# A change to a kernel

A Trainium2 kernel in raw Bass. Each change is traced through the code before it is run; then its result is given, and at the end why.

## The inputs

The reference program's inputs, by name, type and shape:

~~~text
x: float32 [16, 224, 512]
ctx_1024: float32 [16, 750, 512]
ctxb_2048x32: float32 [16, 750, 32]
g_xattn: float32 [1]
g_ffn: float32 [1]
L0_xattn_Wq: float32 [512, 512]
L0_xattn_bq: float32 [512]
L0_xattn_Wk: float32 [512, 512]
L0_xattn_bk: float32 [512]
L0_xattn_Wv: float32 [512, 512]
L0_xattn_bv: float32 [512]
L0_xattn_Wo: float32 [512, 512]
L0_xattn_bo: float32 [512]
L0_ffn_router_w: float32 [512, 16]
L0_ffn_wg_r: float32 [16, 512, 128]
L0_ffn_wu_r: float32 [16, 512, 128]
L0_ffn_wd_r: float32 [16, 128, 512]
L0_ffn_wg_s: float32 [2, 512, 256]
L0_ffn_wu_s: float32 [2, 512, 256]
L0_ffn_wd_s: float32 [2, 256, 512]
~~~

## The kernel

This version passes the check below. Parts that the changes do not touch are left out, as marked.

~~~python
from contextlib import ExitStack
import concourse.bass as bass
from concourse import mybir
F32 = mybir.dt.float32
F32R = mybir.dt.float32r
I32 = mybir.dt.int32
U32 = mybir.dt.uint32
ACT = mybir.ActivationFunctionType
ALU = mybir.AluOpType
AX = mybir.AxisListType
P = 128
B, L, D = 16, 224, 512
S, NF = 750, 32
H, DH = 16, 32
DC = D // P
HC = H // DC
QT, QW = 2, L // 2
KT, KW = 6, S // 6
T = B * L
EPS = 1e-5
THRESHOLD = 0.1
GATE_LOW = 0.1
SCORE_SCALE = float(DH) ** -0.5
HALF_N = (512, S - 512)
HALF_K = (376, S - 376)
XT0, XT1, Q0, Q1, K0, V0 = 0, 1, 2, 3, 4, 12
ITEMS = 18
SPLITS = 10
def attention_phase(nc, x, ctx_t, ctxb, g_xattn, wq, bq, wk, bk, wv, bv, wo, bo, x1):
    q_dram = nc.dram_tensor("q_parts", (B, DC, HC, 2, DH, L), F32, kind="Internal").ap()
    energy_dram = nc.dram_tensor("energy", (B, S), F32, kind="Internal").ap()
    gate_dram = nc.dram_tensor("gate", (B, S), F32, kind="Internal").ap()
    es = ExitStack()
    with es:
        def sb(name, shape, dt=F32):
            return es.enter_context(nc.sbuf_tensor(name, shape, dt))
        def ps(name, shape):
            return es.enter_context(nc.psum_tensor(name, shape, F32))
        def sem(name):
            return es.enter_context(nc.semaphore(name))
# ... lines 41 to 58 left out
        probs_t = sb("probs_t", [P, HC, KT, L])
# ... lines 60 to 122 left out
        maxed = [sem(f"maxed{t}") for t in range(QT)]
        exped = [sem(f"exped{t}") for t in range(QT)]
        flipped = sem("flipped")
        copied_act = sem("copied_act")
        copied_dve = sem("copied_dve")
        rec_done = sem("rec_done")
        rec_x_done = sem("rec_x_done")
        pv_done = sem("pv_done")
        normed = sem("normed")
        out_done = sem("out_done")
        res_ready = sem("res_ready")
        res_done = sem("res_done")
        PRE = {"exped": 1, "flipped": 4, "pv_done": 1, "normed": 1, "rec_x_done": 1,
               "proj_read": 1, "lo_done": 1, "res_done": 2, "x1_stored": 16}
        K_SET, Q_SET = 16 * 4 * HC, 16 * 2
        def by_vector(h, p):
            return p == 1 and h % HC != HC - 1
        ACT_CHUNK, DVE_CHUNK = 3 * HC - (HC - 1), HC - 1
        def copied_before(h, p, vector):
            return sum(by_vector(i, j) == vector for i in range(h + 1) for j in range(3) if (i, j) <= (h, p))
        TABS = 16 * 9
        BATCH_LINKS = 6 + 2 * DC
        flat_t = probs_t[:, :, :, :].rearrange("p a b c -> p (a b c)")
        wv_tmp = probs[:, :, :, :].rearrange("p a b c -> p (a b c)")[:, 0:DC * D].rearrange("p (c n) -> p c n", c=DC)
        block = es.enter_context(nc.Block())
        @block.sync
        def _(sp):
# ... lines 150 to 152 left out
            def at_batch(first, each, n):
                value = first + each * n
                return value if isinstance(n, int) else sp.snap(sp.to_reg(value))
            def load_raw(n, d):
                sp.dma_start(ctx_raw[:, d % 2, :],
                             ctx_t[bass.ds(n, 1), :, d, :].rearrange("a p s -> p (a s)")).then_inc(raw_in[d % 2], 16)
            def load_x(n):
                sp.dma_start(x_in[:, :, :],
                             x[bass.ds(n, 1), :, :].rearrange("a (t p) d -> p (a t) d", p=QW)).then_inc(x_loaded, 16)
            def load_gate(n):
                sp.dma_start(gate_b[:, :], gate_dram[bass.ds(n, 1), :].broadcast_to([P, S])).then_inc(gate_loaded, 16)
            def store_q(n):
                sp.wait_ge(lo_done, PRE["lo_done"] + n * SPLITS + 2)
                for c in range(DC):
                    for part, q_sb in enumerate((q_hi, q_lo)):
                        sp.dma_start(q_dram[bass.ds(n, 1), c, :, part, :, :].rearrange("a j p q -> (a j) p q"),
                                     q_sb[:, c, :].bitcast(F32)).then_inc(q_stored, 16)
            def stack(n, c, heads_done=None):
                ring = c % 2
                split = at_batch(PRE["lo_done"] + 4 + 2 * c, SPLITS, n)
                stored = at_batch(16 * 2 * DC, 16 * 2 * DC, n)
                if heads_done is not None:
# ... lines 175 to 178 left out
                for j in range(HC):
                    for row in range(4):
                        k_sb = k_hi if row < 2 else k_lo
                        sp.dma_start(k_stack[row * DH:(row + 1) * DH, ring * HC + j, :].bitcast(F32),
                                     k_sb[j * DH:(j + 1) * DH, c, :].bitcast(F32)).then_inc(k_stacked[ring], 16)
# ... lines 184 to 213 left out
            def batch(b, last):
                n = b + 1
                if not last:
                    sp.wait_ge(proj_done, b * ITEMS + XT1 + 1)
                    load_x(n)
                    for d in (0, 1):
                        sp.wait_ge(ctx_lo_done, b * DC + d + 3)
                        load_raw(n, d)
                    sp.wait_ge(proj_read, PRE["proj_read"] + b * ITEMS + V0)
                    load_gate(n)
                sp.wait_ge(x1_stored, PRE["x1_stored"] + b * 16)
                sp.dma_start(x_res[:, :, :], x[bass.ds(b, 1), :, :].rearrange("a (t p) d -> p (a t) d", p=QW))\
                    .then_inc(res_loaded, 16)
                stack(b, 2, at_batch(HC, H, b))
                if not last:
                    for d in (2, 3):
                        sp.wait_ge(ctx_lo_done, n * DC + d - 1)
                        load_raw(n, d)
                stack(b, 3, at_batch(2 * HC, H, b))
                if not last:
                    store_q(n)
                    for c in range(2):
                        stack(n, c, at_batch((c + 3) * HC, H, b))
                sp.wait_ge(res_done, PRE["res_done"] + b * QT + QT)
                sp.dma_start(x1[bass.ds(b * L, L), :].rearrange("(t p) d -> p t d", p=QW), x_res[:, :, :])\
                    .then_inc(x1_stored, 16)
            with sp.Fori(0, B - 1) as b:
                batch(b, False)
            batch(B - 1, True)
            sp.wait_ge(x1_stored, PRE["x1_stored"] + B * 16)
        @block.gpsimd
        def _(pool):
# ... lines 246 to 252 left out
            def remainder(lo, full, hi):
                return nc.gpsimd.tensor_tensor(lo, full, hi.bitcast(F32), ALU.subtract)
            def norm_power(n):
                pool.wait_ge(var_ready, n + 1)
                nc.gpsimd.tensor_tensor(rstd0[:, :], var_eps[:, :], minus_half[0:QW, :], ALU.pow).then_inc(rstd0_ready, 1)
            def ctx_remainder(n, d):
                pool.wait_ge(ctx_hi_done, n * DC + d + 1)
                remainder(ctx_lo[:, d, :], ctx_raw[:, d % 2, :], ctx_hi[:, d, :]).then_inc(ctx_lo_done, 1)
            def split_remainder(n, i):
                pool.wait_ge(hi_done, n * SPLITS + i + 1)
                if i < 2:
                    remainder(q_lo[:, 2 * i:2 * i + 2, :].rearrange("p c q -> p (c q)"), fresh[:, :],
                              q_hi[:, 2 * i:2 * i + 2, :].rearrange("p c q -> p (c q)")).then_inc(lo_done, 1)
                else:
                    c, half = divmod(i - 2, 2)
                    at, w = half * HALF_K[0], HALF_K[half]
                    remainder(k_lo[:, c, at:at + w], fresh[:, 0:w], k_hi[:, c, at:at + w]).then_inc(lo_done, 1)
            def spread_reciprocals(b, c):
                pool.wait_ge(rec_done, b * DC + c + 1)
                pool.wait_ge(pv_done, PRE["pv_done"] + b * DC + c)
                nc.gpsimd.tensor_tensor(rec_x[:, :, :].rearrange("p t (h w) -> p (t h) w", w=DH),
                                        rec[:, :, :].rearrange("p t h -> p (t h)").unsqueeze(2).broadcast_to([QW, QT * HC, DH]),
                                        zero[0:QW, :].unsqueeze(2).broadcast_to([QW, QT * HC, DH]), ALU.add)\
                    .then_inc(rec_x_done, 1)
# ... lines 277 to 281 left out
            for d in range(DC):
                ctx_remainder(0, d)
            for i in range(SPLITS):
                split_remainder(0, i)
            def batch(b, last):
                n = b + 1
                if not last:
                    norm_power(n)
                pool.wait_ge(res_loaded, b * 16 + 16)
                pool.wait_ge(bo_ready, 1)
                nc.gpsimd.tensor_tensor(x_res[:, :, :], x_res[:, :, :],
                                        bo_t[0:QW, :].unsqueeze(1).broadcast_to([QW, QT, D]), ALU.add).then_inc(res_ready, 1)
                spread_reciprocals(b, 0)
                if not last:
                    for d in range(DC):
                        ctx_remainder(n, d)
                    split_remainder(n, 0)
                    split_remainder(n, 1)
                spread_reciprocals(b, 1)
                if not last:
                    for i in range(2, 6):
                        split_remainder(n, i)
                spread_reciprocals(b, 2)
                if not last:
                    for i in range(6, SPLITS):
                        split_remainder(n, i)
                spread_reciprocals(b, 3)
            with pool.Fori(0, B - 1) as b:
                batch(b, False)
            batch(B - 1, True)
        @block.scalar
        def _(act):
            act.wait_ge(tabs_in, TABS)
            act.activation(tanh_g[:, :], g_col[:, :], ACT.Tanh).then_inc(tanh_ready, 1)
            def exponentials(b, h):
                for t in range(QT):
                    act.wait_ge(maxed[t], b * H + h + 1)
                    act.wait_ge(flipped, PRE["flipped"] + b * 3 * H + 3 * (h - 1))
                    act.activation(probs[0:QW, h % 2, t, :], score[t][0:QW, 0:S], ACT.Exp,
                                   bias=neg_max[:, h % 2, t:t + 1], accum_out=row_sum[:, t, h:h + 1]).then_inc(exped[t], 1)
            def copy_flipped(b, h):
                for p in range(3):
                    if not by_vector(h, p):
                        act.wait_ge(flipped, PRE["flipped"] + b * 3 * H + 3 * h + p + 1)
                        act.activation(probs_t[0:KW, h % HC, 2 * p:2 * p + 2, :].rearrange("k a q -> k (a q)"),
                                       flip[(3 * h + p) % 2][0:KW, 0:2 * L], ACT.Relu).then_inc(copied_act, 1)
            def copy_values(n, kt):
                act.wait_ge(proj_done, n * ITEMS + V0 + kt + 1)
                act.activation(v_sb[0:KW, kt, :], proj[0:KW, :], ACT.Copy).then_inc(proj_read, 1)
            def split_high(n, i, first):
                act.wait_ge(proj_read, PRE["proj_read"] + n * ITEMS + Q0 + i + 1)
                if i < 2:
                    if not first:
                        act.wait_ge(q_stored, n * 16 * 2 * DC)
                    act.activation(q_hi[:, 2 * i:2 * i + 2, :].rearrange("p c q -> p (c q)"), fresh[:, :], ACT.Copy)\
                        .then_inc(hi_done, 1)
                else:
                    c, half = divmod(i - 2, 2)
                    at, w = half * HALF_K[0], HALF_K[half]
                    if not first:
                        act.wait_ge(k_stacked[c % 2], K_SET * (2 * n + c // 2 - 1))
                    act.activation(k_hi[:, c, at:at + w], fresh[:, 0:w], ACT.Copy).then_inc(hi_done, 1)
            for i in range(SPLITS):
                split_high(0, i, True)
            copy_values(0, 0)
            copy_values(0, 1)
            def batch(b, last):
                n = b + 1
                for h in range(H):
                    exponentials(b, h)
                    if h < KT - 2:
                        copy_values(b, h + 2)
                    if not last and h >= 6:
                        split_high(n, h - 6, False)
                    if h:
                        copy_flipped(b, h - 1)
                copy_flipped(b, H - 1)
                if not last:
                    copy_values(n, 0)
                    copy_values(n, 1)
            with act.Fori(0, B - 1) as b:
                batch(b, False)
            batch(B - 1, True)
        @block.vector
        def _(dve):
            links = [0]
            def link(ins, base=0):
                links[0] += 1
                ins.then_inc(dve_chain, 1)
                dve.wait_ge(dve_chain, base + links[0])
            free = {"exped": exped, "flipped": [flipped], "pv_done": [pv_done], "normed": [normed],
                    "rec_x_done": [rec_x_done], "proj_read": [proj_read], "lo_done": [lo_done],
                    "res_done": [res_done], "x1_stored": [x1_stored]}
            given = [(s, PRE[name]) for name, sems in free.items() for s in sems]
            for i, (s, count) in enumerate(given):
                nc.vector.memset(token[:, i:i + 1], 0.0).then_inc(s, count)
# ... lines 378 to 384 left out
            def norm_statistics(n, base):
                dve.wait_ge(x_loaded, n * 16 + 16)
                nc.vector.bn_stats(stats[:, 0, :], x_in[:, 0, :])
                link(nc.vector.bn_stats(stats[:, 1, :], x_in[:, 1, :]), base)
                nc.vector.memset(token[:, 15:16], 0.0)
                nc.vector.bn_aggr(moments[:, 0, :], stats[:, 0, :])
                link(nc.vector.bn_aggr(moments[:, 1, :], stats[:, 1, :]), base)
                nc.vector.tensor_scalar(var_eps[:, :], moments[:, :, 1], EPS, None, ALU.add).then_inc(var_ready, 1)
            def normalize(n, base):
                dve.wait_ge(rstd0_ready, n + 1)
                link(nc.vector.tensor_tensor(newton[:, :], rstd0[:, :], rstd0[:, :], ALU.mult), base)
                link(nc.vector.tensor_tensor(newton[:, :], newton[:, :], var_eps[:, :], ALU.mult), base)
                link(nc.vector.tensor_scalar(newton[:, :], newton[:, :], -0.5, 1.5, ALU.mult, ALU.add), base)
                link(nc.vector.tensor_tensor(rstd[:, :], rstd0[:, :], newton[:, :], ALU.mult), base)
                for t in range(QT):
                    nc.vector.tensor_scalar(x_in[:, t, :], x_in[:, t, :], moments[:, t, 0:1], rstd[:, t:t + 1],
                                            ALU.subtract, ALU.mult).then_inc(xn_ready, 1)
            def ctx_high(n, d, first):
                ring = d % 2
                dve.wait_ge(raw_in[ring], 16 * (2 * n + d // 2 + 1))
                if not first:
                    dve.wait_ge(proj_done, n * ITEMS)
                nc.vector.tensor_copy(ctx_hi[:, d, :], ctx_raw[:, ring, :]).then_inc(ctx_hi_done, 1)
            def copy_xt(n, t):
                dve.wait_ge(proj_done, n * ITEMS + XT0 + t + 1)
                nc.vector.tensor_copy(xn_t[:, :, t * QW:(t + 1) * QW],
                                      proj[:, 0:DC * QW].rearrange("p (c q) -> p c q", c=DC)).then_inc(proj_read, 1)
            def read_split(n, i):
                dve.wait_ge(proj_done, n * ITEMS + Q0 + i + 1)
                dve.wait_ge(lo_done, PRE["lo_done"] + n * SPLITS + i)
                if i < 2:
                    for k in range(2):
                        c = 2 * i + k
                        ins = nc.vector.tensor_scalar(fresh[:, k * L:(k + 1) * L], proj[:, k * L:(k + 1) * L],
                                                      bq_col[:, c:c + 1], None, ALU.add)
                    ins.then_inc(proj_read, 1)
                else:
                    c, half = divmod(i - 2, 2)
                    at, w = half * HALF_K[0], HALF_K[half]
                    if i == 2:
                        dve.wait_ge(gate_loaded, n * 16 + 16)
                    nc.vector.scalar_tensor_tensor(fresh[:, 0:w], proj[:, 0:w], bk_col[:, c:c + 1],
                                                   gate_b[:, at:at + w], ALU.add, ALU.mult).then_inc(proj_read, 1)
            def maxima(b, h):
                for t in range(QT):
                    dve.wait_ge(scored[t], b * H + h + 1)
                    nc.vector.tensor_reduce(neg_max[:, h % 2, t:t + 1], score[t][0:QW, 0:S], axis=AX.X, op=ALU.max,
                                            negate=True).then_inc(maxed[t], 1)
            def copy_flipped(b, h):
                for p in range(3):
                    if by_vector(h, p):
                        dve.wait_ge(flipped, PRE["flipped"] + b * 3 * H + 3 * h + p + 1)
                        nc.vector.tensor_scalar(probs_t[0:KW, h % HC, 2 * p:2 * p + 2, :].rearrange("k a q -> k (a q)"),
                                                flip[(3 * h + p) % 2][0:KW, 0:2 * L], 0.0, None, ALU.max)\
                            .then_inc(copied_dve, 1)
            def reciprocals(b, c, base):
                for t in range(QT):
                    dve.wait_ge(exped[t], PRE["exped"] + b * H + (c + 1) * HC)
                dve.wait_ge(rec_x_done, PRE["rec_x_done"] + b * DC + c)
                link(nc.vector.reciprocal(rec[:, :, :], row_sum[:, :, c * HC:(c + 1) * HC]), base)
                nc.vector.tensor_scalar(rec[:, :, :], rec[:, :, :], 0.0, None, ALU.max).then_inc(rec_done, 1)
            def normalize_output(b, c, base):
                dve.wait_ge(pv_done, PRE["pv_done"] + b * DC + c + 1)
                link(nc.vector.tensor_copy(rec_b[:, :], pv[:, L:2 * L]), base)
                nc.vector.tensor_tensor(out_t[:, c, :], pv[:, 0:L], rec_b[:, :], ALU.mult).then_inc(normed, 1)
# ... lines 450 to 460 left out
                ctx_high(0, d, True)
            dve.wait_ge(bvwo_done, 1)
            dve.wait_ge(tanh_ready, 1)
            link(nc.vector.tensor_tensor(bo_t[:, :], pv[:, :], bo_t[:, :], ALU.add))
            nc.vector.tensor_scalar(bo_t[:, :], bo_t[:, :], tanh_g[:, :], None, ALU.mult).then_inc(bo_ready, 1)
            for t in range(QT):
                copy_xt(0, t)
            for i in range(SPLITS):
                read_split(0, i)
            setup_links = links[0]
            def batch(b, last):
                n = b + 1
                base = setup_links + b * BATCH_LINKS
                links[0] = 0
                for h in range(H):
                    maxima(b, h)
                    if h and h % HC == 0:
                        reciprocals(b, h // HC - 1, base)
                    if not last:
                        if h == 0:
                            norm_statistics(n, base)
                        if h == 2:
                            normalize(n, base)
                        if 4 <= h < 8:
                            ctx_high(n, h - 4, False)
                        if 4 <= h < 6:
                            copy_xt(n, h - 4)
                        if h >= 6:
                            read_split(n, h - 6)
                    if h > HC and h % HC == 1:
                        normalize_output(b, h // HC - 1, base)
                    if h:
                        copy_flipped(b, h - 1)
                reciprocals(b, DC - 1, base)
                copy_flipped(b, H - 1)
                normalize_output(b, DC - 1, base)
                dve.wait_ge(res_ready, b + 1)
                for t in range(QT):
                    dve.wait_ge(out_done, b * QT + t + 1)
                    nc.vector.scalar_tensor_tensor(x_res[:, t, :], flip[t][0:QW, :], tanh_g[0:QW, :], x_res[:, t, :],
                                                   ALU.mult, ALU.add).then_inc(res_done, 1)
                return links[0]
            with dve.Fori(0, B - 1) as b:
                assert batch(b, False) == BATCH_LINKS
            batch(B - 1, True)
        @block.tensor
        def _(pe):
# ... lines 508 to 513 left out
            def take_proj(n, i):
                pe.wait_ge(proj_read, PRE["proj_read"] + n * ITEMS + i)
            def transpose_x(n, t):
                take_proj(n, XT0 + t)
                pe.wait_ge(xn_ready, n * QT + t + 1)
                for c in range(DC):
                    ins = nc.tensor.transpose(proj[:, c * QW:(c + 1) * QW], x_in[:, t, c * P:(c + 1) * P],
                                              ident[0:QW, 0:QW])
                ins.then_inc(proj_done, 1)
            def project_q(n, i):
                take_proj(n, Q0 + i)
                for k in range(2):
                    c = 2 * i + k
                    for d in range(DC):
                        ins = nc.tensor.matmul(proj[:, k * L:(k + 1) * L], wq_sb[:, d, c * P:(c + 1) * P], xn_t[:, d, :],
                                               start=(d == 0), stop=(d == DC - 1))
                ins.then_inc(proj_done, 1)
            def project_k(n, i):
                c, half = divmod(i, 2)
                at, w = half * HALF_K[0], HALF_K[half]
                take_proj(n, K0 + i)
                if i == 0:
                    pe.wait_ge(ctx_lo_done, n * DC + DC)
                for d in range(DC):
                    for k, (wp, xp) in enumerate(((wk_hi, ctx_hi), (wk_hi, ctx_lo), (wk_lo, ctx_hi))):
                        ins = nc.tensor.matmul(proj[:, 0:w], wp[:, d, c * P:(c + 1) * P], xp[:, d, at:at + w],
                                               start=(d == 0 and k == 0), stop=(d == DC - 1 and k == 2))
                ins.then_inc(proj_done, 1)
            def project_v(n, kt):
                take_proj(n, V0 + kt)
                for d in range(DC):
                    for k, (xp, wp) in enumerate(((ctx_hi, wv_hi), (ctx_hi, wv_lo), (ctx_lo, wv_hi))):
                        ins = nc.tensor.matmul(proj[0:KW, :], xp[:, d, kt * KW:(kt + 1) * KW], wp[:, d, :],
                                               start=(d == 0 and k == 0), stop=(d == DC - 1 and k == 2))
                ins.then_inc(proj_done, 1)
            def scores(b, h):
                c = h // HC
                if h % HC == 0:
                    pe.wait_ge(k_stacked[c % 2], K_SET * (2 * b + c // 2 + 1))
                    pe.wait_ge(q_stacked[c % 2], Q_SET * (2 * b + c // 2 + 1))
                slot = h % (2 * HC)
                for t in range(QT):
                    pe.wait_ge(exped[t], PRE["exped"] + b * H + h)
                    at = 0
                    for w in HALF_N:
                        ins = nc.tensor.matmul(score[t][0:QW, at:at + w], q_stack[:, slot, t * QW:(t + 1) * QW],
                                               k_stack[:, slot, at:at + w], start=True, stop=True)
                        at += w
                    ins.then_inc(scored[t], 1)
            def wait_copied(b, h, p):
                vector = by_vector(h, p)
                done, each = (copied_dve, DVE_CHUNK) if vector else (copied_act, ACT_CHUNK)
                pe.wait_ge(done, b * DC * each + copied_before(h, p, vector))
            def flip_probs(b, h):
                for t in range(QT):
                    pe.wait_ge(exped[t], PRE["exped"] + b * H + h + 1)
                for p in range(3):
                    g = 3 * h + p
                    if g < 2:
                        pe.wait_ge(res_done, PRE["res_done"] + (b - 1) * QT + g + 1)
                    else:
                        wait_copied(b, (g - 2) // 3, (g - 2) % 3)
                    for k in range(2):
                        for t in range(QT):
                            kt = 2 * p + k
                            ins = nc.tensor.transpose(flip[g % 2][0:KW, k * L + t * QW:k * L + (t + 1) * QW],
                                                      probs[0:QW, h % 2, t, kt * KW:(kt + 1) * KW], ident[0:QW, 0:QW])
                    ins.then_inc(flipped, 1)
            def attend(b, c):
                pe.wait_ge(normed, PRE["normed"] + b * DC + c)
                pe.wait_ge(rec_x_done, PRE["rec_x_done"] + b * DC + c + 1)
                for t in range(QT):
                    nc.tensor.matmul(pv[:, L + t * QW:L + (t + 1) * QW], rec_x[:, t, :], ident[0:QW, 0:QW],
                                     start=True, stop=True)
                h = c * HC + HC - 1
                pe.wait_ge(copied_act, b * DC * ACT_CHUNK + copied_before(h, 2, False))
                pe.wait_ge(copied_dve, b * DC * DVE_CHUNK + copied_before(h, 2, True))
                for kt in range(KT):
                    for j in range(HC):
                        at = (c * HC + j) * DH
                        ins = nc.tensor.matmul(pv[j * DH:(j + 1) * DH, 0:L], v_sb[0:KW, kt, at:at + DH],
                                               probs_t[0:KW, j, kt, :], start=(kt == 0), stop=(kt == KT - 1))
                ins.then_inc(pv_done, 1)
            def project_out(b, t):
                pe.wait_ge(normed, PRE["normed"] + b * DC + DC)
                for c in range(DC):
                    ins = nc.tensor.matmul(flip[t][0:QW, :], out_t[:, c, t * QW:(t + 1) * QW], wo_sb[:, c, :],
                                           start=(c == 0), stop=(c == DC - 1))
                ins.then_inc(out_done, 1)
            for t in range(QT):
                transpose_x(0, t)
            for i in range(2):
                project_q(0, i)
            pe.wait_ge(w_lo, 2)
            for i in range(2 * DC):
                project_k(0, i)
            project_v(0, 0)
            project_v(0, 1)
            def batch(b, last):
                n = b + 1
                for h in range(H):
                    scores(b, h)
                    if h < KT - 2:
                        project_v(b, h + 2)
                    elif not last:
                        if h < 6:
                            transpose_x(n, h - 4)
                        elif h < 8:
                            project_q(n, h - 6)
                        else:
                            project_k(n, h - 8)
                    if h > HC and h % HC == 1:
                        attend(b, h // HC - 1)
                    if h:
                        flip_probs(b, h - 1)
                flip_probs(b, H - 1)
                attend(b, DC - 1)
                if not last:
                    project_v(n, 0)
                for t in range(QT):
                    project_out(b, t)
                if not last:
                    project_v(n, 1)
            with pe.Fori(0, B - 1) as b:
                batch(b, False)
            batch(B - 1, True)
E_R, TOP, MID = 16, 2, 128
MID_S = 512
GATE_UP = 2 * MID
NTK = B * QT
GT = 4
GROUPS, GTOK = NTK // GT, GT * QW
SLOT_TILES = TOP * T // P + E_R
ASTEP = 4
MAX_TILES = T // P
def experts_phase(nc, x1, g_ffn, router_w, w_gu, w_d, ws_gu, ws_d, out):
    xn_rows = nc.dram_tensor("xn_rows", (T, D), F32, kind="Internal").ap()
    xn_cols = nc.dram_tensor("xn_cols", (GROUPS, P, DC, GTOK), F32, kind="Internal").ap()
    y_slots = nc.dram_tensor("y_slots", (SLOT_TILES * P, D), F32, kind="Internal").ap()
    outer = ExitStack()
    with outer:
        def sb(name, shape, dt=F32):
            return outer.enter_context(nc.sbuf_tensor(name, shape, dt))
# ... lines 657 to 664 left out
        with inner:
            def sbi(name, shape, dt=F32):
                return inner.enter_context(nc.sbuf_tensor(name, shape, dt))
# ... lines 668 to 673 left out
            routed_in = inner.enter_context(nc.semaphore("routed_in"))
            with nc.psum_tensor("logit", [P, NTK * E_R], F32) as logit:
# ... lines 676 to 680 left out
def normalize_tokens(nc, x1, g_ffn, router_w, w_gu, w_d, ws_gu, ws_d, xn_rows, xn_cols,
                     shared, tanh_g2, gu_sb, d_sb, ident2, routed_in, logit):
    es = ExitStack()
    with es:
        def sb(name, shape, dt=F32):
            return es.enter_context(nc.sbuf_tensor(name, shape, dt))
        def sem(name):
            return es.enter_context(nc.semaphore(name))
# ... lines 689 to 702 left out
        turn = [es.enter_context(nc.psum_tensor(f"turn{t}", [P, 512], F32)) for t in range(GT)]
# ... lines 704 to 719 left out
        PAIRS = GROUPS // 2
        @block.sync
        def _(sp):
            def load(g, r):
                sp.dma_start(rows[:, r, :, :], x1[bass.ds(g * GTOK, GTOK), :].rearrange("(t p) d -> p t d", p=QW))\
                    .then_inc(x1_in[r], 16)
# ... lines 726 to 729 left out
            def pair(i, last):
                for r in range(2):
                    g = 2 * i + r
                    sp.wait_ge(xn2_ready, GT * g + GT)
                    sp.dma_start(xn_rows[bass.ds(g * GTOK, GTOK), :].rearrange("(t p) d -> p t d", p=QW), rows[:, r, :, :])\
                        .then_inc(rows_stored[r], 16)
                    sp.wait_ge(cols_ready, GT * g + GT)
                    sp.dma_start(xn_cols[bass.ds(g, 1), :, :, :].rearrange("a p c q -> p (a c) q"), cols[:, r, :, :])\
                        .then_inc(cols_stored[r], 16)
                    if not last:
                        sp.wait_ge(rows_stored[r], 16 * i + 16)
                        load(g + 2, r)
            with sp.Fori(0, PAIRS - 1) as i:
                pair(i, False)
            pair(PAIRS - 1, True)
            for r in range(2):
# ... lines 746 to 748 left out
        def _(pool):
            pool.memset(ident2[:, :], 0.0).then_inc(consts2, 1)
            pool.memset(minus_half2[:, :], -0.5).then_inc(consts2, 1)
            pool.wait_ge(consts2, 2)
            pool.affine_select(out=ident2[:, :], in_=ident2[:, :], compare_op=ALU.not_equal, fill=1.0,
                               base=0, pattern=[[-1, P]], channel_multiplier=1).then_inc(consts2, 1)
            pool.wait_ge(consts2, 3)
            with pool.Fori(0, GROUPS) as g:
                pool.wait_ge(var2_ready, g + 1)
                nc.gpsimd.tensor_tensor(r0[:, :], var2[:, :], minus_half2[0:QW, :], ALU.pow).then_inc(r0_ready, 1)
# ... lines 759 to 779 left out
        def _(dve):
            links = [0]
            def link(ins, base):
                links[0] += 1
                ins.then_inc(chain2, 1)
                dve.wait_ge(chain2, base + links[0])
            LINKS = 12
# ... lines 787 to 817 left out
        def _(pe):
            pe.wait_ge(consts2, 3)
            pe.wait_ge(small_in, 32)
            def tile(i, r, t, first):
                q = (2 * i + r) * GT + t
                pe.wait_ge(xn2_ready, q + 1)
                if not (first and r == 0):
                    pe.wait_ge(cols_ready, q - GT + 1)
                for c in range(DC):
# ... lines 827 to 836 left out
            with pe.Fori(1, PAIRS) as i:
                for r in range(2):
                    for t in range(GT):
                        tile(i, r, t, False)
def assign_slots(nc, tanh_g2, weight, slot_i, slot_token, tile_expert, prev_expert, logit):
    es = ExitStack()
    with es:
        def sb(name, shape, dt=F32):
            return es.enter_context(nc.sbuf_tensor(name, shape, dt))
        def sem(name):
            return es.enter_context(nc.semaphore(name))
        PAD_T, PAD_E = NTK // 2, E_R // 2
        CHUNK = 16
        CHUNKS = TOP * NTK // CHUNK
        before = sb("before", [QW, P])
# ... lines 852 to 875 left out
        counts = es.enter_context(nc.psum_tensor("counts", [P, NTK * E_R], F32))
        earlier = es.enter_context(nc.psum_tensor("earlier", [P, NTK * E_R], F32))
        table = es.enter_context(nc.psum_tensor("table", [P, 512], F32))
# ... lines 879 to 886 left out
        CONSTS = 12
# ... lines 888 to 890 left out
            def iota(dst, pattern, base=0, step=0):
                pool.iota(dst, pattern=pattern, base=base, channel_multiplier=step,
                          allow_small_or_imprecise_dtypes=True).then_inc(consts3, 1)
# ... lines 894 to 908 left out
        def _(act):
            act.wait_ge(shifted, 1)
            act.activation(probs2[:, :, :], probs2[:, :, :], ACT.Exp).then_inc(exped2, 1)
        @block.vector
        def _(dve):
            links = [0]
            def link(ins):
                links[0] += 1
                ins.then_inc(chain3, 1)
                dve.wait_ge(chain3, links[0])
            def by_expert(ap):
                return ap.unsqueeze(2).broadcast_to([QW, NTK, E_R])
            def by_token(ap):
                return ap.unsqueeze(1).broadcast_to([QW, NTK, E_R])
            logits = logit[0:QW, :].rearrange("p (t e) -> p t e", e=E_R)
            dve.wait_ge(consts3, CONSTS)
# ... lines 925 to 979 left out
            for n in range(CHUNKS):
# ... lines 981 to 984 left out
                def against(ap, width):
                    return ap.unsqueeze(2).broadcast_to([QW, CHUNK, width])
                nc.vector.tensor_tensor(row_hot[:, ring, :, :], slot_iota[:, :].unsqueeze(1).broadcast_to([QW, CHUNK, P]),
                                        against(part_f[:, 0, k, t:t + CHUNK], P), ALU.is_equal).then_inc(hot_ready, 1)
# ... lines 989 to 1003 left out
        def _(pe):
            pe.wait_ge(consts3, CONSTS)
            pe.wait_ge(picks_ready, 1)
            flat = any_pick[:, :, :].rearrange("p t e -> p (t e)")
            nc.tensor.matmul(counts[:, :], ones[:, :], flat, start=True, stop=True).then_inc(counted, 1)
            nc.tensor.matmul(earlier[:, :], before[:, :], flat, start=True, stop=True).then_inc(counted, 1)
            for n in range(CHUNKS):
                pe.wait_ge(hot_ready, 2 * n + 2)
                for a in range(CHUNK):
                    ins = nc.tensor.matmul(table[:, 0:SLOT_TILES], row_hot[:, n % 2, a, :], tile_hot[:, n % 2, a, :],
                                           start=(n == 0 and a == 0), stop=(n == CHUNKS - 1 and a == CHUNK - 1))
                ins.then_inc(hot_used, 1)
def routed_experts(nc, xn_rows, y_slots, gu_sb, d_sb, ident2, slot_token, tile_expert, prev_expert, routed_in):
    es = ExitStack()
    with es:
        def sb(name, shape, dt=F32):
            return es.enter_context(nc.sbuf_tensor(name, shape, dt))
        def ps(name):
            return es.enter_context(nc.psum_tensor(name, [P, 512], F32))
        def sem(name):
            return es.enter_context(nc.semaphore(name))
        STEPS = SLOT_TILES // ASTEP
# ... lines 1026 to 1051 left out
        def loop(engine, step):
            step(0, True, False)
            with engine.Fori(1, STEPS - 1) as i:
                step(i, False, False)
            step(STEPS - 1, False, True)
# ... lines 1057 to 1060 left out
            def take_waits(n):
                nc.gpsimd.tensor_tensor(spare[:, n:n + 1], spare[:, 7:8], spare[:, 7:8], ALU.add).then_inc(spare_set, 1)
# ... lines 1063 to 1083 left out
        def _(sp):
            with sp.Fori(0, STEPS) as i:
                for k in range(ASTEP):
                    sp.wait_ge(y_copied, i * ASTEP + k + 1)
                    sp.dma_start(y_slots[bass.ds((i * ASTEP + k) * P, P), :], y_sb[:, k, :]).then_inc(y_stored[k], 16)
            for k in range(ASTEP):
                sp.wait_ge(y_stored[k], 16 * STEPS)
        @block.scalar
        def _(act):
            def copy_y(q, k, i, first):
                act.wait_ge(y_done2, q + 1)
                if not first:
                    act.wait_ge(y_stored[k], 16 * i)
                act.activation(y_sb[:, k, :], y_bank[k % 2][:, :], ACT.Copy).then_inc(y_copied, 1)
# ... lines 1098 to 1117 left out
            def copy_x(q, k, early):
                dve.wait_ge(x_turned, q + 1)
                if not early:
                    dve.wait_ge(gu_done, q - 1)
                nc.vector.tensor_copy(xg_t[:, k % 2, :, :].rearrange("p c q -> p (c q)"), turn_x[k % 2][:, :])\
                    .then_inc(xg_t_ready, 1)
            def copy_h(q, k, early):
                dve.wait_ge(h_turned, q + 1)
                if not early:
                    dve.wait_ge(y_done2, q - 1)
                nc.vector.tensor_copy(hid_t2[:, k % 2, :], turn_h[:, 0:P]).then_inc(hid_t_ready, 1)
            def step(i, first, last):
                for k in range(ASTEP):
                    q = i * ASTEP + k
                    if not (first and k == 0):
                        copy_h(q - 1, (k - 1) % 2, first and k < 3)
                    if not (last and k == ASTEP - 1):
                        copy_x(q + 1, k + 1, first and k < 1)
                    dve.wait_ge(silu2_done, q + 1)
                    if not (first and k < 2):
                        dve.wait_ge(h_turned, q - 1)
                    nc.vector.tensor_tensor(hid2[:, k % 2, :], silu_g[:, k % 2, :], gu_ps[k % 2][:, MID:GATE_UP], ALU.mult)\
                        .then_inc(hid2_done, 1)
# ... lines 1141 to 1145 left out
            def turn(q, k, i, early):
                pe.wait_ge(gathered[k], 16 * i + 16)
                if not early:
                    pe.wait_ge(xg_t_ready, q - 1)
                for c in range(DC):
                    ins = nc.tensor.transpose(turn_x[k % 2][:, c * P:(c + 1) * P], xg[:, k, c * P:(c + 1) * P], ident2[:, :])
                ins.then_inc(x_turned, 1)
            def turn_hidden(q, k, early):
                pe.wait_ge(hid2_done, q + 1)
                if not early:
                    pe.wait_ge(hid_t_ready, q)
                nc.tensor.transpose(turn_h[:, 0:P], hid2[:, k % 2, :], ident2[:, :]).then_inc(h_turned, 1)
            def gate_up(q, k, expert, chunks):
                for c in chunks:
                    ins = nc.tensor.matmul(gu_ps[k % 2][:, 0:GATE_UP], xg_t[:, k % 2, c, :],
                                           gu_sb[:, bass.ds(expert, 1), c, :].rearrange("p a m -> p (a m)"),
                                           start=(c == 0), stop=(c == DC - 1))
                if c == DC - 1:
                    ins.then_inc(gu_done, 1)
            def down(q, k, expert, early):
                pe.wait_ge(hid_t_ready, q + 1)
                if not early:
                    pe.wait_ge(y_copied, q - 1)
                nc.tensor.matmul(y_bank[k % 2][:, :], hid_t2[:, k % 2, :],
                                 d_sb[:, bass.ds(expert, 1), :].rearrange("p a n -> p (a n)"),
                                 start=True, stop=True).then_inc(y_done2, 1)
            def expert_of(table, q):
                return pe.value_load(table[0:1, bass.ds(q, 1)], min_val=0, max_val=E_R - 1)
# ... lines 1174 to 1196 left out
def shared_and_combine(nc, x1, xn_cols, y_slots, shared, tanh_g2, weight, slot_i, out):
    es = ExitStack()
    with es:
        def sb(name, shape, dt=F32):
            return es.enter_context(nc.sbuf_tensor(name, shape, dt))
        def ps(name):
            return es.enter_context(nc.psum_tensor(name, [P, 512], F32))
        def sem(name):
            return es.enter_context(nc.semaphore(name))
        SC = MID_S // P
# ... lines 1207 to 1239 left out
        def loop(engine, step):
            with engine.Fori(0, GROUPS - 1) as g:
                step(g, False)
            step(GROUPS - 1, True)
        @block.sync
        def _(sp):
            def load_cols(g):
                sp.dma_start(xc[:, :, :], xn_cols[bass.ds(g, 1), :, :, :].rearrange("a p c q -> p (a c) q")).then_inc(xc_in, 16)
            def load_total(g):
                sp.dma_start(total[:, :, :], x1[bass.ds(g * GTOK, GTOK), :].rearrange("(t p) d -> p t d", p=QW))\
                    .then_inc(total_in, 16)
            load_cols(0)
            load_total(0)
            def step(g, last):
                if not last:
                    sp.wait_ge(xc_ready, g + 1)
                    load_cols(g + 1)
                for t in range(GT):
                    sp.wait_ge(combined, PRE4["combined"] + GT * g + t + 1)
                    sp.dma_start(out[bass.ds(g * GTOK + t * QW, QW), :], total[:, t, :]).then_inc(out_stored, 16)
                if not last:
                    sp.wait_ge(out_stored, 16 * (GT * g + GT))
                    load_total(g + 1)
# ... lines 1263 to 1268 left out
            def take_waits(n):
                nc.gpsimd.tensor_tensor(spare2[:, n:n + 1], spare2[:, 7:8], spare2[:, 7:8], ALU.add).then_inc(spare_set2, 1)
# ... lines 1271 to 1292 left out
        def _(act):
            def step(g, last):
                for j in range(SC):
                    act.wait_ge(gate_done2, SC * g + j + 1)
                    act.wait_ge(hid_done3, PRE4["hid_done3"] + SC * g + j - 1)
                    act.activation(silu_s[:, j % 2, :], gate_bank[j % 2][:, 0:GTOK], ACT.Silu).then_inc(silu_done3, 1)
            loop(act, step)
        @block.vector
        def _(dve):
            links = [0]
            def link(ins, base):
                links[0] += 1
                ins.then_inc(chain4, 1)
                dve.wait_ge(chain4, base + links[0])
# ... lines 1307 to 1309 left out
            def split_cols(n, base):
                dve.wait_ge(xc_in, 16 * n + 16)
                link(nc.vector.tensor_copy(xc_hi[:, :, :], xc[:, :, :]), base)
                nc.vector.tensor_tensor(xc_lo[:, :, :], xc[:, :, :], xc_hi[:, :, :].bitcast(F32), ALU.subtract)\
                    .then_inc(xc_ready, 1)
            split_cols(0, 0)
            FIRST, LINKS = links[0], SC + 1 + 2 * GT
# ... lines 1317 to 1347 left out
            LINKS = SC + 1 + GT
# ... lines 1349 to 1375 left out
def kernel(**inputs):
# ... lines 1377 to 1400 left out
    for name, value in laid.items():
        arrays[f"in_{name}"] = np.ascontiguousarray(value)
        dram[name] = nc.dram_tensor(f"in_{name}", value.shape, mybir.dt.from_np(value.dtype), kind="ExternalInput").ap()
    out = nc.dram_tensor("out", (T, D), F32, kind="ExternalOutput").ap()
# ... lines 1405 to 1407 left out
def program(nc, x, ctx_t, ctxb, g_xattn, wq, bq, wk, bk, wv, bv, wo, bo,
            g_ffn, router_w, w_gu, w_d, ws_gu, ws_d, out):
    x1 = nc.dram_tensor("x1", (T, D), F32, kind="Internal").ap()
    attention_phase(nc, x, ctx_t, ctxb, g_xattn, wq, bq, wk, bk, wv, bv, wo, bo, x1)
    experts_phase(nc, x1, g_ffn, router_w, w_gu, w_d, ws_gu, ws_d, out)
~~~

## The check

Each version is built for the chip and then run in the instruction-level simulator with its race detector on. The run must end, and the outputs must be finite and agree with the reference within bounds. A version can fail by a data race, a semaphore race, a deadlock, NaN or inf, wrong values, a read of memory that it has not written, or a refusal by the build. The simulator fills memory that was never written with NaN and refuses most reads of bytes that still belong to an earlier tile.

## Change 1, to the kernel above

~~~diff
--- before.py
+++ after.py
@@ -136,8 +136,8 @@
                "proj_read": 1, "lo_done": 1, "res_done": 2, "x1_stored": 16}
         K_SET, Q_SET = 16 * 4 * HC, 16 * 2
         def by_vector(h, p):
-            return p == 1 and h % HC != HC - 1
-        ACT_CHUNK, DVE_CHUNK = 3 * HC - (HC - 1), HC - 1
+            return p == 1
+        ACT_CHUNK, DVE_CHUNK = 2 * HC, HC
         def copied_before(h, p, vector):
             return sum(by_vector(i, j) == vector for i in range(h + 1) for j in range(3) if (i, j) <= (h, p))
         TABS = 16 * 9
@@ -319,8 +319,8 @@
                     act.wait_ge(flipped, PRE["flipped"] + b * 3 * H + 3 * (h - 1))
                     act.activation(probs[0:QW, h % 2, t, :], score[t][0:QW, 0:S], ACT.Exp,
                                    bias=neg_max[:, h % 2, t:t + 1], accum_out=row_sum[:, t, h:h + 1]).then_inc(exped[t], 1)
-            def copy_flipped(b, h):
-                for p in range(3):
+            def copy_flipped(b, h, pieces=range(3)):
+                for p in pieces:
                     if not by_vector(h, p):
                         act.wait_ge(flipped, PRE["flipped"] + b * 3 * H + 3 * h + p + 1)
                         act.activation(probs_t[0:KW, h % HC, 2 * p:2 * p + 2, :].rearrange("k a q -> k (a q)"),
@@ -344,20 +344,24 @@
             for i in range(SPLITS):
                 split_high(0, i, True)
             copy_values(0, 0)
+            exponentials(0, 0)
             copy_values(0, 1)
             def batch(b, last):
                 n = b + 1
                 for h in range(H):
-                    exponentials(b, h)
+                    if h:
+                        copy_flipped(b, h - 1)
+                        exponentials(b, h)
                     if h < KT - 2:
                         copy_values(b, h + 2)
                     if not last and h >= 6:
                         split_high(n, h - 6, False)
-                    if h:
-                        copy_flipped(b, h - 1)
-                copy_flipped(b, H - 1)
+                copy_flipped(b, H - 1, (0, 1))
                 if not last:
                     copy_values(n, 0)
+                copy_flipped(b, H - 1, (2,))
+                if not last:
+                    exponentials(n, 0)
                     copy_values(n, 1)
             with act.Fori(0, B - 1) as b:
                 batch(b, False)
@@ -467,13 +471,16 @@
                 copy_xt(0, t)
             for i in range(SPLITS):
                 read_split(0, i)
+            maxima(0, 0)
             setup_links = links[0]
             def batch(b, last):
                 n = b + 1
                 base = setup_links + b * BATCH_LINKS
                 links[0] = 0
                 for h in range(H):
-                    maxima(b, h)
+                    if h:
+                        copy_flipped(b, h - 1)
+                        maxima(b, h)
                     if h and h % HC == 0:
                         reciprocals(b, h // HC - 1, base)
                     if not last:
@@ -489,11 +496,11 @@
                             read_split(n, h - 6)
                     if h > HC and h % HC == 1:
                         normalize_output(b, h // HC - 1, base)
-                    if h:
-                        copy_flipped(b, h - 1)
+                copy_flipped(b, H - 1)
                 reciprocals(b, DC - 1, base)
-                copy_flipped(b, H - 1)
                 normalize_output(b, DC - 1, base)
+                if not last:
+                    maxima(n, 0)
                 dve.wait_ge(res_ready, b + 1)
                 for t in range(QT):
                     dve.wait_ge(out_done, b * QT + t + 1)
@@ -564,10 +571,11 @@
                 vector = by_vector(h, p)
                 done, each = (copied_dve, DVE_CHUNK) if vector else (copied_act, ACT_CHUNK)
                 pe.wait_ge(done, b * DC * each + copied_before(h, p, vector))
-            def flip_probs(b, h):
-                for t in range(QT):
-                    pe.wait_ge(exped[t], PRE["exped"] + b * H + h + 1)
-                for p in range(3):
+            def flip_probs(b, h, pieces):
+                if pieces[0] == 0:
+                    for t in range(QT):
+                        pe.wait_ge(exped[t], PRE["exped"] + b * H + h + 1)
+                for p in pieces:
                     g = 3 * h + p
                     if g < 2:
                         pe.wait_ge(res_done, PRE["res_done"] + (b - 1) * QT + g + 1)
@@ -608,11 +616,15 @@
             for i in range(2 * DC):
                 project_k(0, i)
             project_v(0, 0)
+            scores(0, 0)
             project_v(0, 1)
             def batch(b, last):
                 n = b + 1
                 for h in range(H):
-                    scores(b, h)
+                    if h:
+                        flip_probs(b, h - 1, (0, 1))
+                        scores(b, h)
+                        flip_probs(b, h - 1, (2,))
                     if h < KT - 2:
                         project_v(b, h + 2)
                     elif not last:
@@ -624,16 +636,16 @@
                             project_k(n, h - 8)
                     if h > HC and h % HC == 1:
                         attend(b, h // HC - 1)
-                    if h:
-                        flip_probs(b, h - 1)
-                flip_probs(b, H - 1)
+                flip_probs(b, H - 1, (0, 1))
+                if not last:
+                    project_v(n, 0)
+                flip_probs(b, H - 1, (2,))
                 attend(b, DC - 1)
                 if not last:
-                    project_v(n, 0)
+                    scores(n, 0)
+                    project_v(n, 1)
                 for t in range(QT):
                     project_out(b, t)
-                if not last:
-                    project_v(n, 1)
             with pe.Fori(0, B - 1) as b:
                 batch(b, False)
             batch(B - 1, True)
~~~

### Trace

1. Hunks in order.
 - `by_vector` becomes `p == 1`. `ACT_CHUNK` becomes 8 and `DVE_CHUNK` 4; these feed the waits on `copied_act` and `copied_dve`.
 - ACT `copy_flipped` takes a list of pieces.
 - ACT batch: `copy_flipped(b, h - 1)` moves before `exponentials(b, h)`. Head 0 of the next batch moves to the end of the batch, and the tail becomes pieces 0 and 1, `copy_values(n, 0)`, piece 2, `exponentials(n, 0)`, `copy_values(n, 1)`. This touches `probs`, `probs_t`, `v_sb`, `exped`.
 - DVE: `maxima(0, 0)` goes into setup, `copy_flipped` before `maxima`, and `maxima(n, 0)` before the residual.
 - PE `flip_probs` takes pieces, and waits on `exped` only when piece 0 is in the list.
 - PE batch: `flip_probs(h-1,(0,1))`, `scores(h)`, `flip_probs(h-1,(2,))`, then projection, then `attend`. In the tail `project_v(n, 0)` comes between the last flips, before `attend(b, DC - 1)`.

2. Counts. Over 16 heads ACT copies pieces 0 and 2, so 32 = DC * 8. DVE copies piece 1, so 16 = DC * 4. For `attend(0)`, h = 3: `copied_before(3, 2, False)` is 8 and `copied_before(3, 2, True)` is 4. For the last head they are 32 and 16. The constants agree with the loops.

3. Does the new order form a waiting cycle at h = 1?
 - PE flips (0,0), with `res_done` needing 2 + (b-1)*2 + 1 = 1 at b = 0, already preset to 2. It then flips (0,1), which needs 2.
 - `scores(0,1)` needs `exped` >= 1 + 1, which `exponentials(0,0)` in setup gives.
 - Flip (0,2), g = 2, needs copy (0,0) by ACT, which ACT issues at the start of h = 1.
 - ACT's copy (0,2) needs flip (0,2), which PE issues after `scores(1)`; `scores(1)` does not need ACT's later work. DVE copies (0,1), then takes `maxima(1)`.
 Every wait is served by earlier work on the other queue, so no cycle appears.

4. Batch boundary.
 - PE: `attend(b,3)`, `scores(n,0)`, `project_v(n,1)`, `project_out`. DVE: `normalize_output(3)`, `maxima(n,0)`, residual. ACT: `exponentials(n,0)`, `copy_values(n,1)`.
 - `scores(n,0)` needs `exped` 1 + 16n, which head 15 gives.
 - `project_v(n,1)` needs `copy_values(n,0)`, issued earlier by ACT.
 - `project_out` writes `flip[0]` and `flip[1]`, last read by the copies of g = 46 (DVE) and 47 (ACT). `attend(b,3)` has already waited for 32 and 16 copies, so those reads are over. The boundary does not stall on the printed lines; the waits of `stack` on heads done are partly left out.

5. Is `probs` slot h % 2 free for `exponentials`? The wait is 4 + 48b + 3(h-1), which is met once all three flips of head h-2 have completed. For (n,0) it is 48n + 1, which is head 14's last flip of the previous batch. The slot is free.

6. Is `probs_t` slot h % HC free when copied? `probs_t` is `[P, HC, KT, L]`, four slots, so head 4 reuses slot 0. Its reader is `attend(b, 0)`, at `if h > HC and h % HC == 1`, so h = 5.
 - Before the change, PE at h = 5 issued `scores(5)`, a projection, `attend(0)`, then `flip_probs(4)`. The copies of head 4 waited for flips that complete after `attend(0)`; the Trainium skill's tensor engine page says matmuls start and complete in program order. That order was the only protection, since `copy_flipped` waits on `flipped` alone, not on `pv_done`.
 - After the change, PE at h = 5 issues flips (4,0) and (4,1), `scores(5)`, flip (4,2), a projection, then `attend(0)`.

7. Running h = 5 of batch 0.
 - ACT copy (4,0) waits `flipped` >= 4 + 12 + 1 = 17, met by the first flip, and writes `probs_t[0:KW, 0, 0:2, :]`.
 - Flip (4,2) is g = 14, so it waits for the copy of (12 // 3, 12 % 3) = (4, 0) to finish. Slot 0, tiles 0 and 1 therefore already hold head 4 when `attend(0)` starts: wrong data on every schedule.
 - DVE copy (4,1) waits `flipped` >= 18 and writes tiles 2 and 3 of slot 0. Does `attend(0)` wait for it, or it for `attend(0)`? `attend(0)` waits `normed` 1, `rec_x_done` 2, `copied_act` 8 and `copied_dve` 4. The DVE count of 4 is head 3's copy. `rec_x_done` 2 follows `rec_done` from `reciprocals(0)`, which DVE issues at h = 4, before copy (4,1). So no.
 - ACT copy (4,2) waits `flipped` >= 19, which flip (4,2) gives, and writes tiles 4 and 5 of slot 0. PE goes on from that flip to the `project_out`-free path: one `transpose_x` and `attend(0)`, whose matmuls read `probs_t[0:KW, 0, kt, :]` for kt 4 and 5. `transpose_x(0 + 1, 1)` waits on `proj_read` and `xn_ready` only; `proj_read` up to that item follows `copy_xt(n, 0)` at DVE's h = 4, and nothing of ACT's copy (4,2).
 These write-read pairs across engines have no semaphore between them.

8. Could the order be given from elsewhere, by `scores(5)`? It waits `exped` for head 4, which ACT raised at its h = 4, before any copy of head 4. So that wait does not cover it either.

9. The remaining moved read: `v_sb`. `copy_values(n, 0)` writes `v_sb[0:KW, 0, :]`, and `attend(b, 3)` reads every kt of it. Before, `project_v(n, 0)` followed `attend(b, 3)` on PE. Now it precedes it, and ACT issues `copy_values(n, 0)` ahead of copy (15,2), which `attend(b,3)` awaits through `copied_act` 32. The next batch's values are read there, in an ordered but wrong way. It comes later than head 4.

10. Weighing. Slot 0 of `probs_t` is rewritten before its reader in the first batch, partly in order (tiles 0 and 1, wrong values seen only at the end) and partly with nothing ordering it (DVE copy (4,1), ACT copy (4,2) against `attend(0)`). The unordered pairs are met first, during the run, by the race detector. Wrong values would follow if it did not report. The forecast is a data race.

Verdict before the run: it fails with a data race (chance of passing: 3 in 100).

### Result

The version failed with a data race.

~~~text
RaceCondition: Single-core race (core 0)
READ(probs_t) without proper synchronization with prior op WRITE(probs_t) which is DVE instruction #82, but this READ is only synchronized with DVE instructions through #81.
Prior Instruction I-1405 : DVE TensorScalarPtr wait:S[flipped]>=R[DVE_tmp_1402] out=[dt.float32@probs_t_set+448:[[5376, 125], [1, 448]]] in=[dt.float32@flip1_set:[[512, 125], [1, 448]], 0] op0=AluOpType.max reverse0=False op1=AluOpType.bypass reverse1=False apply_transpose=False is_tensor_scalar_addr=False is_scalar_tensor_tensor=False is_tensor_tensor_scan=False negate_second_output=False  update:S[copied_dve]++1
Current Instruction I-2288 :  PE Matmult out=[dt.float32@pv_set:[[512, 32], [1, 224]]] in=[dt.float32@probs_t_set+448:[[5376, 125], [1, 224]], dt.float32@v_sb_set+1024:[[3072, 125], [1, 32]]] start_tensor_calc=False stop_tensor_calc=False tile_size=(128, 32) tile_position=(0, 0) 
~~~

## Trying a fix

Step 7 found it: DVE copy (4,1), I-1405, #82, writes `probs_t` at +448 unordered with `attend`'s matmul I-2288. `attend` must precede head 4's flips, whose `flipped` counts then cover all three copies. Step 9's `v_sb` overwrite needs `project_v(n, 0)` after `attend` and ACT reordered.

~~~diff
--- before.py
+++ after.py
@@ -357,9 +357,7 @@
                     if not last and h >= 6:
                         split_high(n, h - 6, False)
-                copy_flipped(b, H - 1, (0, 1))
+                copy_flipped(b, H - 1)
                 if not last:
                     copy_values(n, 0)
-                copy_flipped(b, H - 1, (2,))
-                if not last:
                     exponentials(n, 0)
                     copy_values(n, 1)
@@ -622,4 +620,6 @@
                 n = b + 1
                 for h in range(H):
+                    if h > HC and h % HC == 1:
+                        attend(b, h // HC - 1)
                     if h:
                         flip_probs(b, h - 1, (0, 1))
@@ -635,12 +635,8 @@
                         else:
                             project_k(n, h - 8)
-                    if h > HC and h % HC == 1:
-                        attend(b, h // HC - 1)
-                flip_probs(b, H - 1, (0, 1))
+                flip_probs(b, H - 1, (0, 1, 2))
+                attend(b, DC - 1)
                 if not last:
                     project_v(n, 0)
-                flip_probs(b, H - 1, (2,))
-                attend(b, DC - 1)
-                if not last:
                     scores(n, 0)
                     project_v(n, 1)
~~~

Each `attend` now precedes the flips whose copies reuse its `probs_t` slots, and `copy_values(n, 0)` follows the last reader of `v_sb`. The new risk is a deadlock: `attend(b, 0)` before `scores(5)` needs copies of head 3 and `reciprocals(b, 0)`, all issued at h = 4 and fed by `scores(4)`. In the tail ACT finishes copy (15,2) before waiting for `project_v(n, 0)`. The left-out lines of `stack` remain a smaller risk; a pass is likely. Chance of passing: 86 in 100.

The patched version passed the check.

The patch cures the fault. The pass bears out both mends together, though neither alone; the patched version was not run on a chip. It gives up `project_v(n, 0)` between the last flips. Cause: "must precede head 4's flips" is too strong: with `pv_done` waits before the copies, flips (4,0) and (4,1) could stay ahead. "needs `project_v(n, 0)` after `attend`" is too strong as well: with ACT reordered and a `pv_done` wait before `copy_values(n, 0)`, `project_v(n, 0)` could stay between the last flips. Forecast: "all issued at h = 4 and fed by `scores(4)`" is false: head 3's flips feed its copies.

## Why change 1 failed

A slot of a ring may be refilled once its last reader is done, and where that reader is on another engine the next writer's waits, or earlier ones on its queue, have to imply that. Before the change PE's order gave this to ACT's copies; on DVE `normalize_output(b, 0, base)`, with its `pv_done` wait, also stood ahead of `copy_flipped(b, 4)`. Change 1 took both away: it put head 4's flips ahead of `attend(b, 0)` on PE, and `copy_flipped(b, 4)` ahead of `normalize_output(b, 0, base)` on DVE. The fault is real on a chip: the Trainium skill's architecture page calls unsynced concurrent access a real hazard. The change was not run there.

The trace in hindsight. The forecast was right, and step 7 decided it. Step 6 is false in "That order was the only protection": in the kernel before the change, DVE also ran `normalize_output(b, 0, base)` at h = 5 ahead of `copy_flipped(b, 4)`, and its wait for `pv_done` 2 held copy (4,1) back until `attend(b, 0)` had finished. For ACT's copies the PE order did stand alone. The failing run does not test the deadlock checks of steps 3 and 4 beyond the point of the race. The patched version keeps step 3's order at h = 1 and ran to its end; at the boundary it moves `project_v(n, 0)` behind `attend(b, DC - 1)`. Step 9's second fault was mended in the same patch and never showed in a run of its own, so it rests on the code.

To carry over. When producer work is moved earlier past the last reader of a ring slot, or the next writer past a call whose wait held it, list what held the next writer back, including waits of neighbouring calls on the writer's own queue, and check that a wait still covers the old reader.
